# A change to a kernel

A Trainium2 kernel in raw Bass for eight cores. Each change is traced through the code before it is run; then its result is given, and at the end why.

## The inputs

From the reference program:

~~~python
kernel_name = 'mk_seq_postln_d1_jaxref_2048_d8f579'
~~~

The reference program's inputs, by name, type and shape, before any split over the cores:

~~~text
L0_attn_x: float32 [2, 4096, 2048]
L0_attn_wq_down: float32 [1536, 2048]
L0_attn_wq_up: float32 [2048, 1536]
L0_attn_wq_rope: float32 [1024, 1536]
L0_attn_q_norm_w: float32 [1536]
L0_attn_wkv_down: float32 [512, 2048]
L0_attn_kv_norm_w: float32 [512]
L0_attn_wkv_up: float32 [4096, 512]
L0_attn_wk_rope: float32 [64, 2048]
L0_attn_wo: float32 [2048, 2048]
L0_ffn_router_weight: float32 [8, 2048]
L0_ffn_sh_gate: float32 [8192, 2048]
L0_ffn_sh_up: float32 [8192, 2048]
L0_ffn_sh_down: float32 [2048, 8192]
L0_ffn_r_gate: float32 [1024, 2048]
L0_ffn_r_up: float32 [1024, 2048]
L0_ffn_r_down: float32 [2048, 1024]
~~~

## The kernel

This version passes the check below. Parts that the changes do not touch are left out, as marked.

~~~python
import numpy as np
from contextlib import ExitStack
import concourse.bass as bass
import concourse.mybir as mybir
from concourse.bass_utils import run_bass_kernel_spmd
F32 = mybir.dt.float32
BF16 = mybir.dt.bfloat16
I32 = mybir.dt.int32
AX = mybir.AxisListType.X
AF = mybir.ActivationFunctionType
ALU = mybir.AluOpType
NH, DN, DR, DV = 16, 128, 64, 128
QR, KVR, D = 1536, 512, 2048
S = 4096
TOK = 1024
EPS_RMS, EPS_LN = 1e-6, 1e-5
PI = float(np.pi)
LN1E4 = float(np.log(10000.0))
NDC = D // 128
NRC = QR // 128
NKC = KVR // 128
NGI = 72
NGR = NGI // 8
NT = TOK // 128
NG = 20
SCALE = float(1.0 / np.sqrt(DN + DR))
class Step:
    def __init__(self, eng, h):
        self.eng, self.h, self.n = eng, h, 0
    def done(self, inst):
        inst.then_inc(self.h, 1)
        self.n += 1
        self.eng.wait_ge(self.h, self.n)
# ... lines 34 to 46 left out
def build_nc():
    nc = bass.Bass("TRN2", target_bir_lowering=False)
    ten, vec, sca, gps, syn = nc.tensor, nc.vector, nc.scalar, nc.gpsimd, nc.sync
    def din(name, shape):
        return nc.dram_tensor(name, shape, F32, kind="ExternalInput").ap()
# ... lines 52 to 70 left out
    out_ = nc.dram_tensor("out", [TOK, D], F32, kind="ExternalOutput").ap()
    qspn = nc.dram_tensor("qspn", [NH, 128, TOK], BF16, kind="Internal").ap()
    qspp = nc.dram_tensor("qspp", [NH, DR, TOK], BF16, kind="Internal").ap()
    wku_r = wku.rearrange("(c p) o -> p c o", p=128)
    st = ExitStack()
    with st:
        def sem(name):
            return st.enter_context(nc.semaphore(name))
        def sb(name, shape, dt, stack=st):
            return stack.enter_context(nc.sbuf_tensor(name, shape, dt))
        def ps(name, shape, stack=st):
            return stack.enter_context(nc.psum_tensor(name, shape, F32))
        ones_b = sb("ones_b", [128, 128], BF16)
        ifq = sb("ifq", [32, 1], F32)
        ifa = sb("ifa", [32, 1], F32)
        ifb = sb("ifb", [32, 1], F32)
        qnw_sb = sb("qnw_sb", [128, NRC], F32)
        bar_s = sb("bar_s", [1, 4], F32)
        iota_t = sb("iota_t", [128, 128], F32)
        ident = sb("ident", [128, 128], BF16)
        s_const = sem("s_const")
        s_iota = sem("s_iota")
# ... lines 93 to 96 left out
        def stage_end():
            vec.tensor_copy(bar_s[:, 0:1], bar_s[:, 1:2]).then_inc(s_stage, 1)
            sca.activation(bar_s[:, 2:3], bar_s[:, 1:2], AF.Copy).then_inc(s_stage, 1)
            for e in (ten, gps, syn):
                e.nop().then_inc(s_stage, 1)
            n_stage[0] += 5
            for e in (ten, vec, sca, gps, syn):
                e.wait_ge(s_stage, n_stage[0])
        OH = sb("OH", [128, NH * TOK], BF16)
        W = sb("W", [128, 32768], BF16)
        t_wo = [sem(f"t_wo{i}") for i in range(4)]
        stBC = ExitStack()
        kvc_bf = sb("kvc_bf", [128, NKC * S], BF16, stBC)
        kr_bf = sb("kr_bf", [128, S], BF16, stBC)
        stA = ExitStack()
        def sbA(name, shape, dt):
            return sb(name, shape, dt, stA)
        cost = sbA("cost", [128, TOK], F32)
        sint = sbA("sint", [128, TOK], F32)
# ... lines 116 to 180 left out
        def qbank(g):
            return pkv[g // 2 % 2][:, (g % 2) * 512:(g % 2) * 512 + 512]
        def a_sp():
# ... lines 184 to 190 left out
            for g4 in range(4):
                syn.wait_ge(a_rp, g4 + 1)
                for hh in range(4):
                    for half in range(2):
                        syn.dma_start(qspp[4 * g4 + hh][32 * half:32 * half + 32, :],
                                      rpb[half][32 * hh:32 * hh + 32, :]
                                      ).then_inc(a_spp, 16)
            for h in range(NH):
# ... lines 199 to 211 left out
            def load_own(t):
                gps.dma_start(OH[:, t * 2048:t * 2048 + 2048], xo[t]).then_inc(p_xo[t], 16)
            def load_wu(h):
                if h >= 4:
                    gps.wait_ge(a_qu, 2 * (h - 4) + 2)
                gps.dma_start(wu_sl[h % 4], wqu[h]).then_inc(p_wu[h % 4], 16)
            def load_wr(g4):
                if g4 >= 2:
                    gps.wait_ge(a_ru, 2 * (g4 - 2) + 2)
                gps.dma_start(wr_sl[g4 % 2], wqr[g4]).then_inc(p_wr[g4 % 2], 16)
# ... lines 222 to 254 left out
        def a_pe():
            ten.wait_ge(s_const, 4)
            ten.wait_ge(s_ident, 1)
            def latents(c):
                b, i = c // 4, c % 4
                if i == 0:
                    ten.wait_ge(p_xo[b], 16)
                    xc = OH[:, b * 2048:b * 2048 + 2048]
                else:
                    z = 3 * b + i - 1
                    ten.wait_ge(p_xz[z % 6], 16 * (z // 6 + 1))
# ... lines 266 to 268 left out
                for dc in range(NDC):
                    if c == 0 and dc % 4 == 0:
                        ten.wait_ge(p_wkv[dc // 4], 16)
                    for half in range(2):
                        o = dc * 576 + half * 288
                        mm = ten.matmul(pkv[c % 2][:, half * 512:half * 512 + 288],
                                        xc[:, dc * 128:dc * 128 + 128],
                                        wkv[:, o:o + 288],
                                        start=(dc == 0), stop=(dc == NDC - 1))
                mm.then_inc(p_mm, 1)
            def turn(c):
                ten.wait_ge(p_nrm, c + 1)
                if c >= 2:
                    ten.wait_ge(p_te, c - 1)
                dst = ptr[c % 2][:].bitcast(BF16)
                for rc in range(NKC):
                    ten.transpose(dst[:, rc * 128:rc * 128 + 128],
                                  kvn[c % 2][:, rc * 128:rc * 128 + 128], ident[:])
                ten.transpose(dst[0:64, 512:640], krn[c % 2][:], ident[:]
                              ).then_inc(p_tr, 1)
            for c in range(32):
                latents(c)
                if c:
                    turn(c - 1)
            for g in range(2 * NRC):
                rc, tt = g // 2, g % 2
                if g < 4:
                    ten.wait_ge(p_nrm, 31 + g // 2)
                else:
                    ten.wait_ge(a_ev, g - 3)
                ten.wait_ge(p_wqd[rc % 5], 16 * (rc // 5 + 1))
# ... lines 300 to 306 left out
                if g == 0:
                    turn(31)
                else:
                    ten.wait_ge(a_ev, g)
                    ten.matmul(pss[(g - 1) % 2][:], ones_b[:], sqb[(g - 1) % 2][:],
# ... lines 312 to 316 left out
            for r in range(8):
                g4, half = r // 2, r % 2
                if r >= 2:
                    ten.wait_ge(a_re, r - 1)
                ten.wait_ge(p_wr[g4 % 2], 16 * (g4 // 2 + 1))
                for rc in range(NRC):
                    for bk in range(2):
                        o = rc * 256 + half * 128
                        mm = ten.matmul(
                            pkv[r % 2][:, bk * 512:bk * 512 + 512],
# ... lines 327 to 330 left out
            for g in range(2 * NH):
                h, tt = g // 2, g % 2
                if g < 4:
                    ten.wait_ge(a_re, 7 + g // 2)
                else:
                    ten.wait_ge(a_qe, g - 3)
                ten.wait_ge(p_wu[h % 4], 16 * (h // 4 + 1))
# ... lines 338 to 343 left out
        def a_act():
            def turned(c):
                sca.wait_ge(p_tr, c + 1)
                sca.activation(
                    kvc_bf[:].rearrange("p (r s) -> p r s", r=NKC)[:, :, c * 128:c * 128 + 128],
                    ptr[c % 2][:].bitcast(BF16)[:, 0:512].rearrange("p (r k) -> p r k", r=NKC),
                    AF.Copy)
                sca.activation(kr_bf[0:64, c * 128:c * 128 + 128],
                               ptr[c % 2][:].bitcast(BF16)[0:64, 512:640],
                               AF.Copy).then_inc(p_te, 1)
            def sines(n):
                for k, dst in enumerate((sint, cost)):
                    sca.wait_ge(p_trd, 2 * n + k + 1)
                    sca.activation(dst[:], dst[:], AF.Sin).then_inc(p_sin, 1)
# ... lines 358 to 363 left out
            for c in range(32):
# ... lines 365 to 368 left out
                sca.wait_ge(p_sq, c + 1)
                sca.activation(sdk[:, c:c + 1], ssk[:, c:c + 1], AF.Sqrt, bias=epsk[:],
                               scale=1.0 / KVR).then_inc(p_rt, 1)
                if c:
                    turned(c - 1)
            turned(31)
            sca.wait_ge(p_small, 64)
            for g in range(2 * NRC):
# ... lines 377 to 379 left out
                sca.activation(qc_bf[:, o:o + 512], qbank(g), AF.Copy,
                               scale=qnw_sb[:, rc:rc + 1])
                if g >= 2:
                    sca.wait_ge(a_ss, g - 1)
# ... lines 384 to 386 left out
            for tt in range(2):
                sca.wait_ge(a_ss, 2 * NRC - 1 + tt)
                sca.activation(rsb[:, tt * 512:tt * 512 + 512], pss[tt][:], AF.Sqrt,
                               bias=epsq[:],
                               scale=1.0 / QR / SCALE ** 2).then_inc(a_rt, 1)
            for r in range(8):
                sca.wait_ge(a_ru, r + 1)
# ... lines 394 to 399 left out
            def tables():
                sincos_steps(vec, step, qpe[0][:], qpe[1][:], tD[:], tC[:],
                             sint[:], cost[:], p_trd)
# ... lines 403 to 487 left out
        def sbC(name, shape, dt):
            return sb(name, shape, dt, stC)
        KT = [sbC(f"KT{i}", [128, S], BF16) for i in range(2)]
        VK = [sbC(f"VK{i}", [128, S], BF16) for i in range(2)]
# ... lines 492 to 494 left out
        P = [sbC(f"P{i}", [128, 1024], BF16) for i in range(3)]
# ... lines 496 to 532 left out
        for h in range(NH):
            for t in range(8, 0, -1):
                G = (t + 1) // 2
                for g in range(G):
                    groups.append((h, t, g, G, min(1024, t * 512 - g * 1024), 8 * h + 8 - t))
        NGRP = len(groups)
        def col(n):
            return (groups[n][0] % 2) * NG + n % NG
        def tile_cols(n):
            c = col(n)
            return slice(c - groups[n][3] + 1, c + 1)
        def ends_tile(n):
            return 0 <= n < NGRP and groups[n][2] == groups[n][3] - 1
        def side_job(n):
            if n >= NGRP:
                return None
            h, k = n // NG, n % NG
            if k < 16 and h + 1 < NH:
                return (h + 1, k)
            if k == 16 and h >= 1:
                return (h - 1, 16)
            return None
        side_no = {}
        for n in range(NGRP):
            if side_job(n):
                side_no[side_job(n)] = len(side_no)
        side_no[NH - 1, 16] = len(side_no)
        def c_sp():
            def load_q(h):
                if h >= 2:
                    syn.wait_ge(c_s, NG * (h - 1))
                syn.dma_start(qn_sl[h % 2][:], qspn[h]).then_inc(c_qn[h % 2], 16)
                syn.dma_start(qp_sl[h % 2][0:64, :], qspp[h]).then_inc(c_qp[h % 2], 16)
            for h in range(NH):
                load_q(h)
        def c_pool():
            def load_wkg(h):
                if h >= 2:
                    gps.wait_ge(c_b, side_no[h - 2, 15] + 1) if h > 2 else gps.wait_ge(c_k0, 16)
                gps.dma_start(wkg[h % 2][:].rearrange("p (c o) -> p c o", c=NKC),
                              wku_r[:, :, h * 256:(h + 1) * 256]
                              ).then_inc(c_wkg[h % 2], 16)
# ... lines 575 to 585 left out
        def c_pe():
# ... lines 587 to 627 left out
            def side(n):
                if side_job(n) is None:
                    return
                h, k = side_job(n)
                m = side_no[h, k]
                if m:
                    ten.wait_ge(c_be, m)
                mm = turn_outputs(h) if k == 16 else build(h, k, pB[:])
                mm.then_inc(c_b, 1)
            def turn_outputs(h):
                for i in range(2):
                    ten.wait_ge(c_on[i], 4 * (h + 1))
                for i in range(8):
                    mm = ten.transpose(pB[:].bitcast(BF16)[:, i * 128:i * 128 + 128],
                                       on[h % 2][:, i * 128:i * 128 + 128], ident[:])
                return mm
            def turn(n):
                width = groups[n][4]
                ten.wait_ge(c_exp, n + 1)
                if n:
                    ten.wait_ge(c_te, n)
                for b in range(width // 128):
                    mm = ten.transpose(pT[:].bitcast(BF16)[:, b * 128:b * 128 + 128],
                                       P[n % 3][:, b * 128:b * 128 + 128], ident[:])
                mm.then_inc(c_t, 1)
            def values(n):
                h, t, g, G, width, tile = groups[n]
                ten.wait_ge(c_te, n + 1)
                if g == 0 and tile >= 2:
                    ten.wait_ge(c_on[tile % 2], tile // 2)
                if n % NG == 0 and h:
                    ten.wait_ge(c_be, side_no[h, 15] + 1)
                for b in range(width // 128):
                    kc = 8 * g + b
                    mm = ten.matmul(
                        pO[tile % 2][:, g * 128:g * 128 + 128],
                        Pt[n % 2][:, b * 128:b * 128 + 128],
                        VK[h % 2][:, kc * 128:kc * 128 + 128],
                        start=(g == 0 and b == 0),
                        stop=(g == G - 1 and b == width // 128 - 1))
                mm.then_inc(c_pv, 1)
            for k in range(8):
                for half in range(2):
                    m = 2 * k + half
                    if m >= 4:
                        ten.wait_ge(c_v0e if half else c_k0e, k - 1)
                    dst = pS[m // 2 % 2][:, (m % 2) * 512:(m % 2) * 512 + 512]
                    build(0, k + 8 * half, dst).then_inc(c_k0, 1)
            ten.wait_ge(c_k0e, 8)
            ten.wait_ge(c_v0e, 8)
            ten.wait_ge(c_msk, 48)
            for n in range(NGRP + 3):
                if n < NGRP:
                    scores(n)
                    side(n)
                if 0 <= n - 2 < NGRP:
                    turn(n - 2)
                if 0 <= n - 3:
                    values(n - 3)
            ten.wait_ge(c_be, side_no[NH - 1, 16])
            turn_outputs(NH - 1).then_inc(c_b, 1)
        def c_act():
            def side_copy(m_key):
                h, k = m_key
                m = side_no[m_key]
                sca.wait_ge(c_b, m + 1)
                if k < 8:
                    dst, src = KT[h % 2][:, k * 512:k * 512 + 512], pB[:]
                elif k < 16:
                    dst, src = VK[h % 2][:, (k - 8) * 512:(k - 8) * 512 + 512], pB[:]
                else:
                    dst, src = OH[:, h * TOK:(h + 1) * TOK], pB[:].bitcast(BF16)
                sca.activation(dst, src, AF.Copy).then_inc(c_be, 1)
            for k in range(8):
                sca.wait_ge(c_k0, 2 * k + 1)
                sca.activation(KT[0][:, k * 512:k * 512 + 512],
                               pS[k % 2][:, 0:512], AF.Copy).then_inc(c_k0e, 1)
            n_wgt = 0
            for n in range(NGRP + 3):
                if side_job(n):
                    side_copy(side_job(n))
                if n < NGRP:
                    h, t, g, G, width, tile = groups[n]
                    c = col(n)
                    sca.wait_ge(c_max, n + 1)
                    sca.activation(P[n % 3][:, 0:width], pS[n % 2][:, 0:width], AF.Exp,
                                   bias=nmx[:, c:c + 1],
                                   accum_out=ssum[:, c:c + 1]).then_inc(c_exp, 1)
                    if ends_tile(n) and G > 1:
                        n_wgt += 1
                        sca.wait_ge(c_top, n_wgt)
                        sca.activation(fac[:, tile_cols(n)], nmx[:, tile_cols(n)], AF.Exp,
                                       bias=top[:, tile % 16:tile % 16 + 1],
                                       scale=-1.0).then_inc(c_wgt, 1)
                if ends_tile(n - 3):
                    h, t, g, G, width, tile = groups[n - 3]
                    c = col(n - 3) - G + 1
                    sca.wait_ge(c_pv, n - 2)
                    sca.wait_ge(c_fac, tile + 1)
                    if G > 1:
                        sca.activation(acc[tile % 2][:], pO[tile % 2][:, 0:128], AF.Copy,
                                       scale=fac[:, c:c + 1]).then_inc(c_o1, 1)
                    else:
                        sca.activation(on[h % 2][:, (t - 1) * 128:t * 128],
                                       pO[tile % 2][:, 0:128], AF.Copy,
                                       scale=fac[:, c:c + 1]).then_inc(c_on[tile % 2], 1)
            side_copy((NH - 1, 16))
        def c_dve():
            step = Step(vec, c_step)
            for k in range(8):
                vec.wait_ge(c_k0, 2 * k + 2)
                vec.tensor_copy(VK[0][:, k * 512:k * 512 + 512],
                                pS[k % 2][:, 512:1024]).then_inc(c_v0e, 1)
            n_wgt = 0
            n_o1 = 0
            for n in range(NGRP + 3):
                if n < NGRP:
                    h, t, g, G, width, tile = groups[n]
                    c = col(n)
                    vec.wait_ge(c_s, n + 1)
                    vec.tensor_reduce(nmx[:, c:c + 1], pS[n % 2][:, 0:width], AX, ALU.max,
                                      negate=True).then_inc(c_max, 1)
                    if ends_tile(n) and G > 1:
                        vec.wait_ge(c_max, n + 1)
                        vec.tensor_reduce(top[:, tile % 16:tile % 16 + 1],
                                          nmx[:, tile_cols(n)], AX,
                                          ALU.min).then_inc(c_top, 1)
                if ends_tile(n - 1):
                    h, t, g, G, width, tile = groups[n - 1]
                    cc = tile_cols(n - 1)
                    u = slice(tile % 16, tile % 16 + 1)
                    if G > 1:
                        n_wgt += 1
                        vec.wait_ge(c_wgt, n_wgt)
                        step.done(vec.scalar_tensor_tensor(
                            junk[:, 0:G], fac[:, cc], 1.0, ssum[:, cc], ALU.mult,
                            ALU.mult, accum_out=tot[:, u]))
                        step.done(vec.reciprocal(rcp[:, u], tot[:, u]))
                        vec.tensor_scalar(fac[:, cc], fac[:, cc], rcp[:, u], 0.0, ALU.mult,
                                          ALU.add).then_inc(c_fac, 1)
                    else:
                        vec.wait_ge(c_exp, n)
                        vec.reciprocal(fac[:, cc], ssum[:, cc]).then_inc(c_fac, 1)
                if 0 <= n - 2 < NGRP:
                    width = groups[n - 2][4]
                    vec.wait_ge(c_t, n - 1)
                    vec.tensor_copy(Pt[n % 2][:, 0:width],
                                    pT[:].bitcast(BF16)[:, 0:width]).then_inc(c_te, 1)
                if ends_tile(n - 3) and groups[n - 3][3] > 1:
                    h, t, g, G, width, tile = groups[n - 3]
                    c = col(n - 3) - G + 1
                    n_o1 += 1
                    vec.wait_ge(c_o1, n_o1)
                    a = acc[tile % 2][:]
                    for k in range(1, G):
                        dst = a if k < G - 1 else on[h % 2][:, (t - 1) * 128:t * 128]
                        last = vec.scalar_tensor_tensor(
                            dst, pO[tile % 2][:, k * 128:k * 128 + 128],
                            fac[:, c + k:c + k + 1], a, ALU.mult, ALU.add)
                        if k < G - 1:
                            step.done(last)
                    last.then_inc(c_on[tile % 2], 1)
        for part in (c_sp, c_pool, c_pe, c_act, c_dve):
            part()
        stage_end()
        stC.close()
        stBC.close()
        xs = sb("xs", [128, NT * D], F32)
        x1T = sb("x1T", [128, NDC * TOK], BF16)
        stg = [sb(f"stg{i}", [128, D], BF16) for i in range(2)]
        gs = [sb(f"gs{i}", [128, 512], BF16) for i in range(2)]
        stats = sb("stats", [128, NT * 24], F32)
        mv = sb("mv", [128, NT * 2], F32)
        sdv = sb("sdv", [128, NT], F32)
        rst = sb("rst", [128, NT], F32)
        nmr = sb("nmr", [128, NT], F32)
        lg = sb("lg", [128, NT * 8], F32)
        lgh = sb("lgh", [128, NT * 8], F32)
        tmk = sb("tmk", [128, NT * 8], F32)
        m1 = sb("m1", [128, NT], F32)
        m2 = sb("m2", [128, NT], F32)
        cmb = sb("cmb", [128, NT], F32)
        rwt = [stg[i][:].bitcast(F32) for i in range(2)]
        pg = [ps(f"pg{i}", [128, 512]) for i in range(2)]
        pu = [ps(f"pu{i}", [128, 512]) for i in range(2)]
        pd4 = ps("pd4", [128, 2048])
        x1T3 = x1T[:].rearrange("p (c t) -> p c t", c=NDC)
        t_xs = [sem(f"t_xs{i}") for i in range(NT)]
        t_wom = sem("t_wom")
        t_res = sem("t_res")
        t_st = sem("t_st")
        t_sd = sem("t_sd")
        t_rt = sem("t_rt")
        t_stg = sem("t_stg")
        t_tr = sem("t_tr")
        t_xt = sem("t_xt")
        t_x1 = sem("t_x1")
        t_gu = [sem(f"t_gu{i}") for i in range(4)]
        t_wd = [sem(f"t_wd{i}") for i in range(4)]
        t_rw = [sem(f"t_rw{i}") for i in range(2)]
        t_gate = sem("t_gate")
        t_up = sem("t_up")
        t_silu = sem("t_silu")
        t_h = sem("t_h")
        t_lg = sem("t_lg")
        t_step = sem("t_step")
        t_m2 = sem("t_m2")
        t_e2 = sem("t_e2")
        t_cmb = sem("t_cmb")
        t_dm = sem("t_dm")
        t_acc = sem("t_acc")
        t_y = sem("t_y")
        t_out = sem("t_out")
        steps = [(0, 0), (1, 0), (0, 1), (1, 1)]
        steps += [(gi, tt) for gi in range(2, NGI) for tt in range(2)]
        step_no = {s: n for n, s in enumerate(steps)}
        N_LG = 128
        logits_after = []
        left = N_LG
        for gi, tt in steps:
            k = left if (gi, tt) == (15, 1) else min(left, 5 - tt) if gi >= 2 else 0
            logits_after.append(k)
            left -= k
        def down_after(gi, tt):
            if (gi, tt) == (15, 1):
                return 0
            return gi // 8 - 1 if tt == 1 and gi >= 16 and gi % 8 == 0 else None
        def down_blocks(g):
            if g < NGR - 1:
                return [(db, i) for db in range(4) for i in range(NT)]
            return [(db, i) for i in range(NT) for db in range(4)]
        def down_no(g, db, i):
            return 32 * g + (db * NT + i if g < NGR - 1 else 4 * i + db)
        def pd(n):
            return pd4[:, (n % 4) * 512:(n % 4) * 512 + 512]
        def gu(gi):
            return W[:, (gi % 4) * 4096:(gi % 4 + 1) * 4096]
        def wd(u):
            return W[:, (4 + u % 4) * 4096:(5 + u % 4) * 4096]
        def xtile(i, a=0, b=D):
            return xs[:, i * D + a:i * D + b]
        def t_sp():
            for i in range(NT):
                syn.dma_start(xtile(i), xr[i * 128:(i + 1) * 128, :]
                              ).then_inc(t_xs[i], 16)
            for r in range(16):
                e, half = r // 2, r % 2
                if r < 2:
                    syn.wait_ge(t_tr, 2 * NT)
                else:
                    syn.wait_ge(t_lg, 8 * (r - 2) + 8)
                syn.dma_start(
                    rwt[half],
                    rw[e:e + 1, half * 1024:half * 1024 + 1024].partition_broadcast(128)
                ).then_inc(t_rw[half], 16)
            for i in range(NT):
                syn.wait_ge(t_y, i + 1)
                syn.dma_start(out_[i * 128:(i + 1) * 128, :],
                              xtile(i)).then_inc(t_out, 16)
            syn.wait_ge(t_out, 16 * NT)
        def t_pool():
            def load_gu(gi):
                gps.dma_start(gu(gi), wgu[gi]).then_inc(t_gu[gi % 4], 16)
            def load_wd(u):
                gps.dma_start(wd(u), wdn[u]).then_inc(t_wd[u % 4], 16)
            for gi in range(4):
                gps.wait_ge(t_wom, NT * (gi // 2 + 1))
                load_gu(gi)
            for u in range(4):
                gps.wait_ge(t_wom, NT * (u // 2 + 3))
                load_wd(u)
            for gi, tt in steps:
                if tt == 1 and gi + 4 < NGI:
                    gps.wait_ge(t_up, step_no[gi, 1] + 1)
                    load_gu(gi + 4)
                g = down_after(gi, tt)
                if g is not None:
                    for db in range(4):
                        gps.wait_ge(t_dm, down_no(g, db, NT - 1) + 1)
                        load_wd((g + 1) * 4 + db)
        def t_pe():
            def turn(i):
                ten.wait_ge(t_stg, i + 1)
                for p in range(2):
                    if i:
                        ten.wait_ge(t_xt, 2 * i + p - 1)
                    for c in range(8):
                        o = (8 * p + c) * 128
                        mm = ten.transpose(pg[p][:].bitcast(BF16)[:, c * 128:c * 128 + 128],
                                           stg[i % 2][:, o:o + 128], ident[:])
                    mm.then_inc(t_tr, 1)
            for db in range(4):
                ten.wait_ge(t_wo[db], 16)
                for i in range(NT):
                    n = db * NT + i
                    if n >= 4:
                        ten.wait_ge(t_res, n - 3)
                    for h in range(NH):
                        mm = ten.matmul(
                            pd(n), OH[:, h * TOK + i * 128:h * TOK + i * 128 + 128],
                            W[:, db * 8192 + h * 512:db * 8192 + h * 512 + 512],
                            start=(h == 0), stop=(h == NH - 1))
                    mm.then_inc(t_wom, 1)
                    if db == 3 and i >= 2:
                        turn(i - 2)
            turn(NT - 2)
            turn(NT - 1)
            def gate_up(gi, tt):
                n = step_no[gi, tt]
                w = n % 2
                ten.wait_ge(t_gu[gi % 4], 16 * (gi // 4 + 1))
                if n < 4:
                    ten.wait_ge(t_xt, 2 * NT)
                for half, bank in enumerate((pg[w], pu[w])):
                    if n >= 2:
                        ten.wait_ge(t_h if half else t_silu, n - 1)
                    for dc in range(NDC):
                        o = half * 2048 + dc * 128
                        mm = ten.matmul(
                            bank[:], gu(gi)[:, o:o + 128],
                            x1T[:, dc * TOK + tt * 512:dc * TOK + tt * 512 + 512],
                            start=(dc == 0), stop=(dc == NDC - 1))
                    mm.then_inc(t_up if half else t_gate, 1)
            def down(g):
                for db, i in down_blocks(g):
                    n = down_no(g, db, i)
                    u = 4 * g + db
                    ten.wait_ge(t_wd[u % 4], 16 * (u // 4 + 1))
                    ten.wait_ge(t_h, step_no[8 * g + 7, i // 4] + 1)
                    if n >= 4:
                        ten.wait_ge(t_acc, n - 3)
                    else:
                        ten.wait_ge(t_cmb, 1)
                    for ic in range(8):
                        o = (g % 2) * 8192 + ic * TOK + i * 128
                        mm = ten.matmul(pd(n), OH[:, o:o + 128],
                                        wd(u)[:, ic * 512:ic * 512 + 512],
                                        start=(ic == 0), stop=(ic == 7))
                    mm.then_inc(t_dm, 1)
            for gi, tt in steps:
                gate_up(gi, tt)
                g = down_after(gi, tt)
                if g is not None:
                    down(g)
            down(NGR - 1)
        def t_act():
            def turned(i):
                for p in range(2):
                    sca.wait_ge(t_tr, 2 * i + p + 1)
                    sca.activation(
                        x1T3[:, 8 * p:8 * p + 8, i * 128:(i + 1) * 128],
                        pg[p][:].bitcast(BF16).rearrange("p (c t) -> p c t", c=8),
                        AF.Copy).then_inc(t_xt, 1)
            for i in range(NT):
                if i >= 3:
                    turned(i - 3)
                sca.wait_ge(t_st, i + 1)
                sca.activation(sdv[:, i:i + 1], sdv[:, i:i + 1],
                               AF.Sqrt).then_inc(t_sd, 1)
                sca.wait_ge(t_stg, i + 1)
                sca.activation(xtile(i), xtile(i), AF.Identity, bias=nmr[:, i:i + 1],
                               scale=rst[:, i:i + 1]).then_inc(t_x1, 1)
            for i in range(NT - 3, NT):
                turned(i)
            for n, (gi, tt) in enumerate(steps):
                sca.wait_ge(t_gate, n + 1)
                if n >= 2:
                    sca.wait_ge(t_h, n - 1)
                sca.activation(gs[n % 2][:], pg[n % 2][:], AF.Silu).then_inc(t_silu, 1)
                if (gi, tt) == (15, 1):
                    sca.wait_ge(t_m2, 1)
                    sca.activation(m2[:], m2[:], AF.Exp).then_inc(t_e2, 1)
            for i in range(NT):
                sca.wait_ge(t_st, NT + i + 1)
                sca.activation(sdv[:, i:i + 1], sdv[:, i:i + 1],
                               AF.Sqrt).then_inc(t_sd, 1)
                sca.wait_ge(t_rt, NT + i + 1)
                sca.activation(xtile(i), xtile(i), AF.Identity, bias=nmr[:, i:i + 1],
                               scale=rst[:, i:i + 1]).then_inc(t_y, 1)
        def t_dve():
            step = Step(vec, t_step)
            def row_norm(i, k):
                step.done(vec.bn_aggr(mv[:, 2 * i:2 * i + 2],
                                      stats[:, i * 24:i * 24 + 24]))
                vec.tensor_scalar(sdv[:, i:i + 1], mv[:, 2 * i + 1:2 * i + 2], 1.0,
                                  EPS_LN, ALU.mult, ALU.add).then_inc(t_st, 1)
                vec.wait_ge(t_sd, NT * k + i + 1)
                step.done(vec.reciprocal(rst[:, i:i + 1], sdv[:, i:i + 1]))
                vec.tensor_scalar(nmr[:, i:i + 1], mv[:, 2 * i:2 * i + 1],
                                  rst[:, i:i + 1], -1.0, ALU.mult,
                                  ALU.mult).then_inc(t_rt, 1)
            for db in range(4):
                for i in range(NT):
                    n = db * NT + i
                    vec.wait_ge(t_wom, n + 1)
                    if db == 0:
                        vec.wait_ge(t_xs[i], 16)
                    xd = xtile(i, db * 512, db * 512 + 512)
                    vec.tensor_tensor(xd, xd, pd(n), ALU.add).then_inc(t_res, 1)
                    vec.wait_ge(t_res, n + 1)
                    step.done(vec.bn_stats(
                        stats[:, i * 24 + db * 6:i * 24 + db * 6 + 6], xd))
                    if db == 3:
                        row_norm(i, 0)
                        vec.wait_ge(t_rt, i + 1)
                        if i >= 2:
                            vec.wait_ge(t_tr, 2 * i - 2)
                        vec.tensor_scalar(stg[i % 2][:], xtile(i),
                                          mv[:, 2 * i:2 * i + 1], rst[:, i:i + 1],
                                          ALU.subtract, ALU.mult).then_inc(t_stg, 1)
            def logits_part(n):
                r, i = n // 8, n % 8
                e, half = r // 2, r % 2
                q = i * 8 + e
                vec.wait_ge(t_rw[half], 16 * (r // 2 + 1))
                if n < NT:
                    vec.wait_ge(t_x1, i + 1)
                if n >= 2:
                    vec.wait_ge(t_lg, n - 1)
                o = (n % 2) * 1024
                vec.scalar_tensor_tensor(
                    pd4[:, o:o + 1024], xtile(i, half * 1024, half * 1024 + 1024), 1.0,
                    rwt[half], ALU.mult, ALU.mult,
                    accum_out=(lg if half else lgh)[:, q:q + 1]).then_inc(t_lg, 1)
            def weights_of_routed():
                l3 = lg[:].rearrange("p (i e) -> p i e", e=8)
                t3 = tmk[:].rearrange("p (i e) -> p i e", e=8)
                vec.wait_ge(t_lg, N_LG)
                step.done(vec.tensor_tensor(lg[:], lg[:], lgh[:], ALU.add))
                step.done(vec.reduce_max(m1[:], l3, axis=AX))
                step.done(vec.tensor_tensor(t3, l3, m1[:].unsqueeze(2).to_broadcast(
                    [128, NT, 8]), ALU.subtract))
                step.done(vec.tensor_scalar(lgh[:], tmk[:], 0.0, -1e30, ALU.is_ge,
                                            ALU.mult))
                step.done(vec.tensor_tensor(tmk[:], tmk[:], lgh[:], ALU.add))
                vec.reduce_max(m2[:], t3, axis=AX).then_inc(t_m2, 1)
                vec.wait_ge(t_e2, 1)
                step.done(vec.tensor_scalar(m1[:], m2[:], 1.0, 0.0, ALU.add, ALU.add))
                step.done(vec.reciprocal(m1[:], m1[:]))
                step.done(vec.tensor_tensor(m2[:], m2[:], m1[:], ALU.mult))
                vec.tensor_tensor(cmb[:], m1[:], m2[:], ALU.add).then_inc(t_cmb, 1)
            def down(g):
                for db, i in down_blocks(g):
                    n = down_no(g, db, i)
                    vec.wait_ge(t_dm, n + 1)
                    xd = xtile(i, db * 512, db * 512 + 512)
                    if g < NGR - 1:
                        vec.tensor_tensor(xd, xd, pd(n), ALU.add).then_inc(t_acc, 1)
                        continue
                    vec.wait_ge(t_cmb, 1)
                    vec.scalar_tensor_tensor(xd, pd(n), cmb[:, i:i + 1], xd, ALU.mult,
                                             ALU.add).then_inc(t_acc, 1)
                    vec.wait_ge(t_acc, n + 1)
                    step.done(vec.bn_stats(
                        stats[:, i * 24 + db * 6:i * 24 + db * 6 + 6], xd))
                    if db == 3:
                        row_norm(i, 1)
            n_lg = 0
            for n, (gi, tt) in enumerate(steps):
                vec.wait_ge(t_up, n + 1)
                vec.wait_ge(t_silu, n + 1)
                if gi % 8 == 0 and gi >= 16:
                    vec.wait_ge(t_dm, 32 * (gi // 8 - 1))
                o = (gi // 8 % 2) * 8192 + (gi % 8) * TOK + tt * 512
                vec.tensor_tensor(OH[:, o:o + 512], gs[n % 2][:], pu[n % 2][:],
                                  ALU.mult).then_inc(t_h, 1)
                for _ in range(logits_after[n]):
                    logits_part(n_lg)
                    n_lg += 1
                if (gi, tt) == (15, 1):
                    weights_of_routed()
                g = down_after(gi, tt)
                if g is not None:
                    down(g)
            down(NGR - 1)
        for part in (t_sp, t_pool, t_pe, t_act, t_dve):
            part()
    return nc
def _qrope_perm():
    idx = []
    for g4 in range(4):
        for h in range(4 * g4, 4 * g4 + 4):
            idx.append(h * 64 + np.arange(0, 64, 2))
        for h in range(4 * g4, 4 * g4 + 4):
            idx.append(h * 64 + np.arange(1, 64, 2))
    return np.concatenate(idx)
def _gate_up(gate, up):
    def blocks(w):
        n = w.shape[0] // 128
        return w.reshape(n, 128, NDC, 128).transpose(0, 3, 2, 1)
    return np.stack([blocks(gate), blocks(up)], axis=2)
def _slabs(w, n):
    c, o = w.shape
    return np.ascontiguousarray(
        w.reshape(c // 128, 128, o // n, n).transpose(2, 1, 0, 3)).reshape(o // n, 128, -1)
def _chunks(x):
    n, d = x.shape
    return np.ascontiguousarray(
        x.reshape(n // 128, 128, d // 128, 128).transpose(0, 3, 2, 1)
    ).reshape(n // 128, 128, -1)
def kernel(**inp):
    f32 = lambda k: np.asarray(inp["L0_" + k], dtype=np.float32)
    x = np.ascontiguousarray(f32("attn_x"))
    T = lambda a: np.ascontiguousarray(a.T)
    wgu = np.concatenate([
        _gate_up(f32("ffn_sh_gate"), f32("ffn_sh_up")),
        _gate_up(f32("ffn_r_gate"), f32("ffn_r_up"))]).reshape(NGI, 128, -1)
    wdn = np.concatenate([f32("ffn_sh_down"), f32("ffn_r_down")], axis=1)
    wdn = wdn.reshape(4, 512, NGR, 8, 128).transpose(2, 0, 4, 3, 1)
    wo = f32("attn_wo").reshape(4, 512, NH, 128).transpose(0, 3, 2, 1)
    kd, kr = T(f32("attn_wkv_down")), T(f32("attn_wk_rope"))
    wkv = np.concatenate([kd[:, 0:256], kr[:, 0::2], kd[:, 256:512], kr[:, 1::2]], axis=1)
    shared = {
        "wqd": _slabs(T(f32("attn_wq_down")), 128),
        "wqu": _slabs(T(f32("attn_wq_up")), 128),
        "wqr": _slabs(T(f32("attn_wq_rope"))[:, _qrope_perm()], 256),
        "qnw": T(f32("attn_q_norm_w").reshape(NRC, 128)),
        "wkv": np.ascontiguousarray(
            wkv.reshape(4, 4, 128, 576).transpose(0, 2, 1, 3)).reshape(4, 128, -1),
        "knw": np.ascontiguousarray(f32("attn_kv_norm_w").reshape(1, KVR)),
        "wku": T(f32("attn_wkv_up")),
        "wo": np.ascontiguousarray(wo).reshape(4, 128, -1),
        "rw": np.ascontiguousarray(f32("ffn_router_weight")),
        "wgu": np.ascontiguousarray(wgu),
        "wdn": np.ascontiguousarray(wdn).reshape(NGR * 4, 128, -1),
    }
    in_maps = []
    cols_l = []
    for core in range(8):
        b, j = core // 4, core % 4
        chunks = [4 * (t - 1) + j for t in range(1, 9)]
        cols = np.concatenate([np.arange(c * 128, c * 128 + 128) for c in chunks])
        cols_l.append((b, cols))
        m = dict(shared)
        m["xo"] = _chunks(x[b][cols])
        order = [j] + [c for c in range(4) if c != j]
        keys = np.concatenate([np.arange(128) + 128 * (4 * b4 + c)
                               for b4 in range(8) for c in order])
        others = keys.reshape(8, 512)[:, 128:].reshape(-1)
        m["xz"] = _chunks(x[b][others])
        m["posk"] = np.ascontiguousarray(keys.astype(np.float32).reshape(32, 128).T)
        m["xr"] = np.ascontiguousarray(x[b][cols])
        hidden = np.repeat(np.array([c > j for c in order]), 128)
        krm = np.zeros((64, 8, 512), np.float32)
        qpm = np.zeros((64, 8, 128), np.float32)
        for r in range(8):
            krm[r, r, hidden] = -1e30
            qpm[r, r, :] = 1.0
        m["krm"] = krm.reshape(64, S)
        m["qpm"] = qpm.reshape(64, TOK)
        m["trim"] = np.where(np.arange(128)[None, :] <= np.arange(128)[:, None],
                             np.float32(0), np.float32(-1e30)).astype(np.float32)
        m["pos"] = cols.astype(np.float32).reshape(1, TOK)
        in_maps.append(m)
    nc = build_nc()
    res = run_bass_kernel_spmd(nc, in_maps, core_ids=list(range(8)))
    full = np.zeros((2, S, D), dtype=np.float32)
    for core in range(8):
        b, cols = cols_l[core]
        full[b, cols, :] = np.asarray(res.results[core]["out"])
    return full
~~~

## The check

Each version is built for the chip and then run in the instruction-level simulator with its race detector on. The run must end, and the outputs must be finite and agree with the reference within bounds. A version can fail by a data race, a semaphore race, a deadlock, NaN or inf, wrong values, a read of memory that it has not written, or a refusal by the build. The simulator fills memory that was never written with NaN and refuses most reads of bytes that still belong to an earlier tile.

## Change 1, to the kernel above

~~~diff
--- before.py
+++ after.py
@@ -812,6 +812,8 @@
         pu = [ps(f"pu{i}", [128, 512]) for i in range(2)]
         pd4 = ps("pd4", [128, 2048])
         x1T3 = x1T[:].rearrange("p (c t) -> p c t", c=NDC)
+        jk = sb("jk", [128, 1024], BF16)
+        pt2 = [pg[1], pu[1]]
         t_xs = [sem(f"t_xs{i}") for i in range(NT)]
         t_wom = sem("t_wom")
         t_res = sem("t_res")
@@ -842,10 +844,11 @@
         steps += [(gi, tt) for gi in range(2, NGI) for tt in range(2)]
         step_no = {s: n for n, s in enumerate(steps)}
         N_LG = 128
+        ROUTED = (44, 1)
         logits_after = []
         left = N_LG
-        for gi, tt in steps:
-            k = left if (gi, tt) == (15, 1) else min(left, 5 - tt) if gi >= 2 else 0
+        for n in range(len(steps)):
+            k = min(left, 2) if n >= 10 else 0
             logits_after.append(k)
             left -= k
         def down_after(gi, tt):
@@ -913,7 +916,7 @@
                         ten.wait_ge(t_xt, 2 * i + p - 1)
                     for c in range(8):
                         o = (8 * p + c) * 128
-                        mm = ten.transpose(pg[p][:].bitcast(BF16)[:, c * 128:c * 128 + 128],
+                        mm = ten.transpose(pt2[p][:].bitcast(BF16)[:, c * 128:c * 128 + 128],
                                            stg[i % 2][:, o:o + 128], ident[:])
                     mm.then_inc(t_tr, 1)
             for db in range(4):
@@ -930,14 +933,12 @@
                     mm.then_inc(t_wom, 1)
                     if db == 3 and i >= 2:
                         turn(i - 2)
-            turn(NT - 2)
-            turn(NT - 1)
             def gate_up(gi, tt):
                 n = step_no[gi, tt]
                 w = n % 2
                 ten.wait_ge(t_gu[gi % 4], 16 * (gi // 4 + 1))
-                if n < 4:
-                    ten.wait_ge(t_xt, 2 * NT)
+                if n < 2:
+                    ten.wait_ge(t_xt, NT if n == 0 else 2 * NT)
                 for half, bank in enumerate((pg[w], pu[w])):
                     if n >= 2:
                         ten.wait_ge(t_h if half else t_silu, n - 1)
@@ -948,6 +949,8 @@
                             x1T[:, dc * TOK + tt * 512:dc * TOK + tt * 512 + 512],
                             start=(dc == 0), stop=(dc == NDC - 1))
                     mm.then_inc(t_up if half else t_gate, 1)
+                    if n == 0:
+                        turn(NT - 2 + half)
             def down(g):
                 for db, i in down_blocks(g):
                     n = down_no(g, db, i)
@@ -956,8 +959,6 @@
                     ten.wait_ge(t_h, step_no[8 * g + 7, i // 4] + 1)
                     if n >= 4:
                         ten.wait_ge(t_acc, n - 3)
-                    else:
-                        ten.wait_ge(t_cmb, 1)
                     for ic in range(8):
                         o = (g % 2) * 8192 + ic * TOK + i * 128
                         mm = ten.matmul(pd(n), OH[:, o:o + 128],
@@ -976,25 +977,27 @@
                     sca.wait_ge(t_tr, 2 * i + p + 1)
                     sca.activation(
                         x1T3[:, 8 * p:8 * p + 8, i * 128:(i + 1) * 128],
-                        pg[p][:].bitcast(BF16).rearrange("p (c t) -> p c t", c=8),
+                        pt2[p][:].bitcast(BF16).rearrange("p (c t) -> p c t", c=8),
                         AF.Copy).then_inc(t_xt, 1)
             for i in range(NT):
-                if i >= 3:
-                    turned(i - 3)
                 sca.wait_ge(t_st, i + 1)
                 sca.activation(sdv[:, i:i + 1], sdv[:, i:i + 1],
                                AF.Sqrt).then_inc(t_sd, 1)
-                sca.wait_ge(t_stg, i + 1)
-                sca.activation(xtile(i), xtile(i), AF.Identity, bias=nmr[:, i:i + 1],
-                               scale=rst[:, i:i + 1]).then_inc(t_x1, 1)
-            for i in range(NT - 3, NT):
+                if i >= 2:
+                    turned(i - 2)
+            for i in range(NT - 2, NT):
                 turned(i)
             for n, (gi, tt) in enumerate(steps):
                 sca.wait_ge(t_gate, n + 1)
                 if n >= 2:
                     sca.wait_ge(t_h, n - 1)
                 sca.activation(gs[n % 2][:], pg[n % 2][:], AF.Silu).then_inc(t_silu, 1)
-                if (gi, tt) == (15, 1):
+                if n < NT:
+                    sca.wait_ge(t_rt, n + 1)
+                    sca.wait_ge(t_stg, n + 1)
+                    sca.activation(xtile(n), xtile(n), AF.Identity, bias=nmr[:, n:n + 1],
+                                   scale=rst[:, n:n + 1]).then_inc(t_x1, 1)
+                if (gi, tt) == ROUTED:
                     sca.wait_ge(t_m2, 1)
                     sca.activation(m2[:], m2[:], AF.Exp).then_inc(t_e2, 1)
             for i in range(NT):
@@ -1042,11 +1045,10 @@
                 vec.wait_ge(t_rw[half], 16 * (r // 2 + 1))
                 if n < NT:
                     vec.wait_ge(t_x1, i + 1)
-                if n >= 2:
-                    vec.wait_ge(t_lg, n - 1)
-                o = (n % 2) * 1024
+                if n:
+                    vec.wait_ge(t_lg, n)
                 vec.scalar_tensor_tensor(
-                    pd4[:, o:o + 1024], xtile(i, half * 1024, half * 1024 + 1024), 1.0,
+                    jk[:], xtile(i, half * 1024, half * 1024 + 1024), 1.0,
                     rwt[half], ALU.mult, ALU.mult,
                     accum_out=(lg if half else lgh)[:, q:q + 1]).then_inc(t_lg, 1)
             def weights_of_routed():
@@ -1094,7 +1096,7 @@
                 for _ in range(logits_after[n]):
                     logits_part(n_lg)
                     n_lg += 1
-                if (gi, tt) == (15, 1):
+                if (gi, tt) == ROUTED:
                     weights_of_routed()
                 g = down_after(gi, tt)
                 if g is not None:
~~~

### Trace

1. Hunks in order.
- `jk` (SBUF, [128,1024] BF16) and `pt2 = [pg[1], pu[1]]` are added.
- `ROUTED = (44, 1)`; logits run two per step from step 10, with no flush at (15,1).
- PE `turn` and ACT `turned` use `pt2` instead of `pg`.
- The tail calls turn(6), turn(7) move inside `gate_up`, after each half of step 0; the `t_xt` wait becomes 8 at step 0 and 16 at step 1.
- PE `down` loses `ten.wait_ge(t_cmb, 1)` for n<4.
- ACT: `turned(i - 2)` follows the Sqrt; the in-place x1 Identity moves into steps 0..7, with `t_rt` and `t_stg` waits.
- Logits write `jk` instead of `pd4` and wait `t_lg >= n`.
- `weights_of_routed` and the ACT Exp move to (44,1).

2. Space in bytes per partition. OH 32768, W 65536, xs 65536, x1T 32768, stg 8192, gs 2048: 206848. stats 768, mv 64, sdv/rst/nmr 96, lg/lgh/tmk 768, m1/m2/cmb 96: 208640. Printed constants 256+12+48+16+512+256 = 1100: 209740. With `jk`'s 2048: 211788, against about 208 KiB. About 1.2 KB remains, enough for padding small tensors to 32 bytes. Lines 93 to 96 are left out, so the total rests on the printed allocations. PSUM stays at 2+2+4 banks.

3. Is `jk` legal? VectorE writes BF16 to SBUF from fp32 inputs; `accum_out` still goes to fp32 `lg`/`lgh`. Nothing reads `jk`, and each rewrite waits for the previous logit through `vec.wait_ge(t_lg, n)`.

4. Transposes. turn(1), p=0 waits `t_xt >= 1`, p=1 waits 2: each bank's previous tile has been evacuated. turn(5) runs at db=3, i=7. Step 0 accumulates in pg[0] and pu[0], so turn(6) and turn(7) in pg[1] and pu[1] share no bank with it. Step 1 writes pg[1]/pu[1] after `t_xt >= 16`, hence after turned(7). Step 0 reads tokens 0..511 of x1T, tiles 0..3, which `t_xt >= 8` covers; ACT's simultaneous writes are to tokens 512 and up.

5. Could the reordered prologue deadlock? ACT iteration 2 does Sqrt 2, then turned(0), which needs turn(0) at PE i=2 and `t_stg >= 1`. DVE row 2 needs `t_tr >= 2`, turn(0) again, which needs only row 0. Middle trip: DVE row 5 needs `t_tr >= 8`, turn(3), which needs turned(2) from ACT iteration 4. Last: turn(7) needs `t_stg >= 8` and `t_xt >= 14`; turned(6) follows turn(6), which is after gate 0. turned(7) precedes ACT's `t_gate` wait, and nothing in turn(7) needs Silu 0. The chain runs out.

6. Moved x1. ACT step n waits `t_rt >= n+1`, so nmr and rst are written, and `t_stg >= n+1`, so DVE has finished reading xtile(n). Logits 0..7 wait `t_x1` up to 8, at DVE steps 10 to 13, by which time ACT's steps 0..7 supply them. The rw load into stg still waits `t_tr >= 16`.

7. Removed `t_cmb` wait. It protected pd4 against the logits, which no longer write there. The remaining old readers are the output-projection adds, through `t_res` 32. PE passed turn(7), whose `t_stg >= 8` follows those adds, so down n=0..3 are ordered.

8. Logit schedule against `down`. Step s runs logits 2(s-10) and 2(s-10)+1. (15,1) is step 4+13*2+1 = 31: logits 42, 43, then `down(0)`. The remaining logits 44..127 run after shared results have been added to xtile. Are outputs therefore wrong? `weights_of_routed` forms e = exp(second - max), m1 = 1/(1+e), m2 = e*m1, cmb = m1+m2, which is 1 apart from rounding for any finite logits. The second-place difference is at most 0, so Exp does not overflow. Thus the altered logits scarcely move the output.

9. The same overlap puts a new DVE read behind DVE writes. Step 32 runs logit 44: r=5, i=4, half=1, reading `xtile(4, 1024, 2048)`. `down(0)` add n = 3*8+4 = 28 writes xtile(4, 1536:2048) with `.then_inc(t_acc, 1)`. Does a wait put that write before the read? For g=0 DVE never waits on `t_acc`; control takes `continue`. Step 32 waits `t_up >= 33`, `t_silu >= 33` and, as gi=16, `t_dm >= 32`. PE's down n=31 waited `t_acc >= 28`, which proves adds 0..27 only. Add 28 needs `t_acc >= 29`.

10. Other possible routes. PE's gate_up(32) waits `t_silu >= 31` and `t_h >= 31`, both from step 30, before `down(0)`. ACT's Silu 32 waits `t_h >= 31` as well. Logit 44 waits `t_lg >= 44`, incremented at step 31 before the adds, and `t_rw[1] >= 48`, whose load waited `t_lg >= 32`. None reaches add 28. The Trainium skill says of VectorE that its drain does not make a same-engine read-after-write safe and that a semaphore is needed. It also measures that one intervening DVE op hides stale data, and here adds 29..31 and the OH multiply intervene; values may survive, but no semaphore orders the pair. The kernel's own style agrees: an add into xd is followed by `vec.wait_ge(t_res, n + 1)` before bn_stats.

11. Neighbours. Logit 45 reads tile 5, written by add 29, but waits `t_lg >= 45`, after logit 44 on the in-order engine. After `down(1)`, step 34 runs logit 48, r=6, half 0, tile 0; gate 34 follows mm 63, which needed `t_acc >= 60`, covering adds 32 and 40. After `down(2)` and `down(3)`, logits 80 and 112 likewise start at tile 0, half 0. Only the first overlap is exposed.

12. Routed weights. At (44,1), step 89, all 128 logits were issued by step 73; `vec.wait_ge(t_lg, N_LG)` holds. ACT's Exp follows its Silu of that step and DVE waits `t_e2` afterwards; last-group adds still wait `t_cmb`. No cycle arises.

13. Weighing: transposes, PSUM banks, space and progress close, and cmb is insensitive to the logits. The fault expected first is DVE logit 44 reading xtile(4) without a wait after add 28, a missing order on every schedule. The remaining doubt is whether the detector credits the four intervening DVE instructions. The forecast is a data race.

Verdict before the run: it fails with a data race (chance of passing: 25 in 100).

### Result

The version failed with a data race.

~~~text
RaceCondition: Single-core race (core 0)
READ(xs) without proper synchronization with prior op WRITE(xs) which is DVE instruction #1792, but this READ is only synchronized with DVE instructions through #1791.
Prior Instruction I-28914 : DVE TensorTensor out=[dt.float32@xs_set+9728:[[16384, 128], [1, 512]]] in=[dt.float32@xs_set+9728:[[16384, 128], [1, 512]], dt.float32@pd4_set:[[2048, 128], [1, 512]]] op=AluOpType.add  update:S[t_acc]++1
Current Instruction I-28927 : DVE TensorScalarPtr out=[dt.bfloat16@jk_set:[[1024, 128], [1, 1024]], dt.float32@lg_set+34:[[64, 128], [1, 1]]] in=[dt.float32@xs_set+9216:[[16384, 128], [1, 1024]], 1, dt.float32@stg1_set:[[1024, 128], [1, 1024]]] op0=AluOpType.mult reverse0=False op1=AluOpType.mult reverse1=False apply_transpose=False is_tensor_scalar_addr=False is_scalar_tensor_tensor=True is_tensor_tensor_scan=False negate_second_output=False  update:S[t_lg]++1
~~~

## Trying a fix

Step 9 found this fault: write #1792 at xs+9728 is add 28, the read at xs+9216 with accumulator lg+34 is logit 44. DVE must wait for all adds of a finished group; one wait after each interleaved `down(g)` serves every later logit.

~~~diff
--- before.py
+++ after.py
@@ -1102,4 +1102,5 @@
                 if g is not None:
                     down(g)
+                    vec.wait_ge(t_acc, 32 * (g + 1))
             down(NGR - 1)
         for part in (t_sp, t_pool, t_pe, t_act, t_dve):
~~~

After `down(0)` the wait is for 32, so add 28 precedes logit 44; later groups give 64, 96 and so on, each count supplied by DVE adds already issued, so no cycle arises. No memory is added. Earlier logit reads followed by adds passed in the failing run. The remaining risk is a hidden fault in the routed weights at (44, 1) or in the last group, whose waits are otherwise intact. Chance of passing: 88 in 100.

The patched version passed the check.

The run confirms that `vec.wait_ge(t_acc, 32 * (g + 1))` closes the race and that the routed weights at `(44, 1)` and the last group pass; the patched version was not run on a chip. It cures the fault but adds more order than needed: by step 11 only the wait after `down(0)` was required, and no logit is left after `down(4)` to `down(7)`. Nor must DVE wait for all adds of that group: by steps 9 and 11 a count of 29 there would order add 28 before logit 44, and the later logits follow through `t_lg`. Neither narrower form was run. DVE gives up running on while its last adds finish. The change is kept whole.

## Why change 1 failed

The deciding rule is that program order on DVE does not order a read behind an earlier write; it comes from the message and from the Trainium skill's page on the Vector engine. In the original kernel `k = left` at `(15, 1)` issued all the remaining logits before `down(0)`, so no logit read `xs` after an add of a group.

On a chip (not run), four DVE operations lie between the pair, and the skill measured that one suffices. A stale finite logit would also leave `cmb` at 1 apart from rounding, since m1 + e·m1 = 1.

The trace in hindsight. Steps 9 and 10 decided it, and the message names the same two accesses. The doubt left in step 13, whether the detector credits the four intervening DVE instructions, is settled: it does not. Step 2 rested on the left-out lines 93 to 96, and the version did build. Step 8's secondary point, logits taken after the shared results entered `xs`, stays in the patched version, which passed; so the outputs kept within the bounds with it.

To carry over. When reads are rescheduled past in-place writes by the same Vector engine, recount which write the newest awaited semaphore value proves. A wait on matmuls throttled by `t_acc` >= n-3 leaves the last four adds unproved.
